# A change to a kernel

A Trainium2 kernel in raw Bass. Each change is traced through the code before it is run; then its result is given, and at the end why.

## The inputs

The reference program's inputs, by name, type and shape:

~~~text
x: float32 [16, 256, 2048]
ctx_4096: float32 [16, 256, 2048]
L0_xattn_Wq: float32 [512, 256]
L0_xattn_Wk: float32 [512, 256]
L0_xattn_Wv: float32 [512, 256]
L0_xattn_Wo: float32 [256, 512]
L0_xattn_bo: float32 [256]
L0_xattn_g: float32 [1, 256, 1]
L0_ffn_W_res: float32 [16, 2048]
L0_ffn_W_pre: float32 [4, 2048]
L0_ffn_W_post: float32 [4, 2048]
L0_ffn_H_res_base: float32 [4, 4]
L0_ffn_H_pre_base: float32 [4]
L0_ffn_H_post_base: float32 [4]
L0_ffn_gate: float32 [1]
L0_ffn_W_branch: float32 [512, 512]
~~~

## The kernel

This version passes the check below. Parts that the changes do not touch are left out, as marked.

~~~python
from contextlib import ExitStack
import concourse.bass as bass
from concourse import mybir
ALU = mybir.AluOpType
ACT = mybir.ActivationFunctionType
AX_X = mybir.AxisListType.X
F32 = mybir.dt.float32
F32R = mybir.dt.float32r
P = 128
BANK = 512
LN_EPS = 1e-5
NORM_FLOOR = 1e-12
STREAMS = 4
SINKHORN_ITERS = 50
SINKHORN_TAU = 0.1
# ... lines 16 to 22 stand in the diff
    def wait_ge(self, sem, value):
# ... lines 24 to 30 stand in the diff
    NT = N // P
    DT = HID // P
    HEADS = HID // DIM_HEAD
    NQ = N // BANK
    PER = NT // NQ
    COLS = N // STREAMS
    KT = COLS // P
    MAPS = w_maps_t.shape[1]
    RES = STREAMS * STREAMS
    TMAX = max(GROUPS) * CT
    FIRST = [sum(GROUPS[:n]) for n in range(len(GROUPS))]
    GROUP_OF = [n for n, size in enumerate(GROUPS) for _ in range(size)]
    SCALE = DIM_HEAD ** -0.5
    PAIRS = NT // 2
# ... lines 45 to 50 stand in the diff
        return keys_of(b) + [("Q", b, i) for i in range(STEPS)]
    order_of_places = [p for b in range(NB) for p in places_of(b)]
    place_ahead = dict(zip(order_of_places[1:], order_of_places))
    TAIL = ("T", NB)
    tasks = {}
    def put(place, *task):
        tasks.setdefault(place, []).append(task)
    for b in range(NB):
        keys = keys_of(b)
# ... lines 60 to 62 left out
        for i in range(NQ):
            put(keys[5 + i], "stat", b, i)
            put(keys[8 + 2 * i], "xmap", b, i)
        put(keys[9], "mean", b)
        put(keys[12], "center", b)
# ... lines 68 to 105 stand in the diff
            r, i = place[2:]
            if r >= 2 and i < 3:
                use_tb(place, "chain", b, r - 2, i)
# ... lines 109 to 118 left out
        else:
# ... lines 120 to 124 left out
            if i == 0:
                use_tb(place, "fg", b * FG + DT * NQ - 1)
            if 4 <= i < NT + 4:
                use_tb(place, "fg", b * FG + DT * NQ + i - 4)
# ... lines 129 to 134 stand in the diff
            return stack.enter_context(nc.sbuf_tensor(name, shape, dt))
        def sem(name):
            return stack.enter_context(nc.semaphore(name))
        s_const = sem("s_const")
# ... lines 139 to 145 stand in the diff
        s_wsum = sem("s_wsum")
        s_ctx = [sem(f"s_ctx{i}") for i in range(NQ)]
# ... lines 148 to 155 left out
        s_tb = sem("s_tb")
        s_tba = sem("s_tba")
# ... lines 158 to 175 left out
        s_rst = sem("s_rst")
# ... lines 177 to 179 left out
        s_wq = sem("s_wq")
        s_lgs = sem("s_lgs")
# ... lines 182 to 191 stand in the diff
        wb = sb("wb", [P, KT, COLS])
        wv = sb("wv", [P, CT, HID])
        wo = sb("wo", [P, DT, C])
        wmap = sb("wmap", [P, NT, MAPS])
        wsum = sb("wsum", [P, MAPS])
        ident = sb("ident", [P, P])
# ... lines 198 to 202 left out
        x_sb = [sb(f"x_sb{i}", [P, CT, N]) for i in range(2)]
# ... lines 204 to 208 left out
        chain_raw = sb("chain_raw", [P, C])
        chain_t = sb("chain_t", [P, C])
        chain_m = sb("chain_m", [P, P])
# ... lines 212 to 220 stand in the diff
        stats2 = sb("stats2", [P, CT, NQ, 6])
# ... lines 222 to 237 left out
        lg = sb("lg", [P, 2 * TMAX, MAPS])
        r2_all = sb("r2_all", [P, NB * CT])
# ... lines 240 to 248 stand in the diff
        kc_bank = stack.enter_context(nc.psum_tensor("kc_bank", [P, BANK], F32))
# ... lines 250 to 252 left out
        def kl_count(b, dt, i):
# ... lines 254 to 261 stand in the diff
            return slice(i * PER, (i + 1) * PER)
        def wait_read(w, n):
            name = tb_names[n]
            if name in SCALAR_READS:
# ... lines 266 to 271 stand in the diff
                (bo_heads[:], bo.rearrange("(a c) -> a c", a=1).broadcast_to([P, C])),
                (base_rows[:], base.rearrange("(a m) -> a m", a=1).broadcast_to([P, MAPS])),
# ... lines 274 to 282 left out
            def load_ctx(b, i):
# ... lines 284 to 287 left out
                nc.sync.dma_start(ctx_sb[b % 2][:, :, quarter(i)],
                                  ctx[b].rearrange("(t p) n -> p t n", p=P)[:, :, quarter(i)]).then_inc(s_ctx[i], 16)
            def load_ctxt(b, i):
                if b:
                    w.wait_ge(s_use, (b - 1) * FG + (DT - 1) * NQ + i + 1)
                nc.sync.dma_start(ctxt[:, quarter_tiles(i), :],
                                  ctx_t[b].rearrange("(t p) c -> p t c", p=P)[:, quarter_tiles(i), :]).then_inc(s_ctxt[i], 16)
            def load_x_t(b, i):
                if b:
                    w.wait_ge(s_xm, (b - 1) * NQ + i + 1)
                nc.sync.dma_start(x_tr[:, quarter_tiles(i), :],
                                  x_t[b].rearrange("(t p) c -> p t c", p=P)[:, quarter_tiles(i), :]).then_inc(s_xt[i], 16)
            def load_x(b, i):
                if b:
                    w.wait_ge(s_x[i], b * 16)
                if b >= 2:
                    w.wait_ge(s_spill[i], (b - 1) * 16)
                    w.wait_ge(s_rst, (b - 2) * NQ + i + 1)
                nc.sync.dma_start(x_sb[b % 2][:, :, quarter(i)],
# ... lines 307 to 313 stand in the diff
                    if task[0] == "load":
                        for i in range(NQ):
# ... lines 316 to 334 stand in the diff
                    load_ctx(0, 0)
# ... lines 336 to 344 left out
            for b in range(NB):
                for place in keys_of(b):
                    behind(place)
                for i in range(STEPS):
# ... lines 349 to 351 left out
                        spill(b, (i - 12) // 4)
# ... lines 353 to 359 stand in the diff
            w = Passed(e)
            def take_tb(*name):
                n = TB[name]
                if n >= 2:
                    wait_read(w, n - 2)
                return tb[n % 2]
# ... lines 366 to 379 left out
            def key_transpose(b, dt, i):
                n = b * FG + dt * NQ + i
                bank = take_tb("fg", n)
                w.wait_ge(s_kexp, kl_count(b, dt, i))
                w.wait_ge(s_const, 2)
                for j in range(PER):
                    at = (i * PER + j) * P
                    t = nc.tensor.transpose(bank[:, j * P:(j + 1) * P], k_exp[:, at:at + P], ident[:])
                t.then_inc(s_tb, 1)
            def key_context(b, dt, i):
# ... lines 390 to 396 left out
                w.wait_ge(s_tba, SCALAR_READS["fg", n])
# ... lines 398 to 402 left out
            def chain(b, dt, k):
                n = b * DT + dt
                bank = take_tb("chain", b, dt, k)
# ... lines 406 to 432 left out
            def query_transpose(b, i):
                n = b * FG + DT * NQ + i
                p = b * PAIRS + i // 2
                bank = take_tb("fg", n)
# ... lines 437 to 439 left out
                t.then_inc(s_tb, 1)
            def attention_out(b, i):
# ... lines 442 to 449 left out
                w.wait_ge(s_tba, SCALAR_READS["fg", n])
                w.wait_ge(s_tbv, VECTOR_READS["chain", b, DT - 1, 2])
# ... lines 452 to 455 left out
            def return_pair(b, p):
# ... lines 457 to 462 left out
                for ct in range(CT):
                    for j in range(2):
                        at = ct * 2 * P + j * P
# ... lines 466 to 471 left out
            def maps_of_x(b, q):
                w.wait_ge(s_xt[q], (b + 1) * 16)
                if q == 0:
                    w.wait_ge(s_small[4], 16)
                    w.wait_ge(s_lg, b)
# ... lines 477 to 482 left out
            def behind(place):
# ... lines 484 to 504 stand in the diff
            for nt in range(NT):
# ... lines 506 to 549 left out
        def vector_program(e):
            w = Passed(e)
            w.wait_ge(s_small[0], 16)
            nc.vector.tensor_scalar(bo_heads[:], bo_heads[:], 1.0 / HEADS, None, ALU.mult).then_inc(s_ready, 1)
            w.wait_ge(s_small[2], 16)
            nc.vector.tensor_scalar(gcol[:], gcol[:], float(C) ** 0.5, None, ALU.mult).then_inc(s_ready, 1)
# ... lines 556 to 569 left out
            def chain_bank(b, dt, k):
                n = b * DT + dt
                m = TB["chain", b, dt, k]
                bank = tb[m % 2]
# ... lines 574 to 627 left out
            def norm_rows(b):
                rows = slice(b * CT, (b + 1) * CT)
# ... lines 630 to 671 left out
            def query_subtract(b, i):
# ... lines 673 to 675 left out
                if p >= QB:
                    last = (p - QB) * 2 + 1
                    w.wait_ge(s_tb, TB["fg", last // NT * FG + DT * NQ + last % NT] + 1)
                nc.vector.tensor_tensor(q_sb[p % QB][:, i % 2, :].rearrange(heads, d=DIM_HEAD),
                                        big[i % 2].rearrange(heads, d=DIM_HEAD),
                                        qmax[:, i % 2, :].unsqueeze(2).broadcast_to([P, HEADS, DIM_HEAD]),
                                        ALU.subtract).then_inc(s_qsub, 1)
            def query_sum(b, p):
                n = b * PAIRS + p
                w.wait_ge(s_half, n + 1)
                nc.vector.tensor_reduce(qsum[:, p % 2, 0, :], qhalf[:], AX_X, ALU.add).then_inc(s_qsum, 1)
# ... lines 687 to 689 left out
                nc.vector.reciprocal(qsum[:, p % 2, 1, :], qsum[:, p % 2, 0, :]).then_inc(s_qsum, 1)
# ... lines 691 to 697 left out
            def residual_pair(b, p):
# ... lines 699 to 701 left out
                cols = slice(p * 2 * P, (p + 1) * 2 * P)
                for ct in range(CT):
                    nc.vector.scalar_tensor_tensor(
                        out=x_sb[b % 2][:, ct, cols], in0=kc_bank[:, ct * 2 * P:(ct + 1) * 2 * P], scalar=gcol[:, ct:ct + 1],
                        in1=x_sb[b % 2][:, ct, cols], op0=ALU.mult, op1=ALU.add).then_inc(s_res, 1)
# ... lines 707 to 712 left out
            def step(instruction):
                instruction.then_inc(s_skd, 1)
                skd[0] += 1
                w.wait_ge(s_skd, skd[0])
            def sinkhorn(gr):
                T = GROUPS[gr] * CT
                first = FIRST[gr]
                logit = slice(slot(first), slot(first) + T)
                tiles = slice(first * CT, first * CT + T)
                acts = gr * SK_ACTS
                skz, skp, skw, sku, skv, ska, skb, skr, bias, soft = (
# ... lines 724 to 731 left out
                def over_streams(v):
# ... lines 733 to 740 stand in the diff
                step(nc.vector.tensor_tensor(skp, skz, over_i(skr), ALU.subtract))
                yield
                w.wait_ge(s_ska, acts + 1)
                step(nc.vector.tensor_reduce(ska, skp, AX_X, ALU.add))
                yield
                w.wait_ge(s_ska, acts + 2)
# ... lines 747 to 752 left out
                w.wait_ge(s_ska, acts + 3)
                step(nc.vector.tensor_reduce(ska, by_column(skp), AX_X, ALU.add))
                yield
                w.wait_ge(s_ska, acts + 4)
# ... lines 757 to 763 left out
                while done < SINKHORN_ITERS:
                    w.wait_ge(s_ska, acts)
# ... lines 766 to 777 left out
                    w.wait_ge(s_ska, acts + 1)
                    step(nc.vector.tensor_tensor(sku, sku, skr, ALU.add))
                    yield
                    w.wait_ge(s_ska, acts + 2)
                    step(nc.vector.tensor_tensor(skv, skv, skr, ALU.add))
                    step(nc.vector.tensor_tensor(skw, skz, over_i(sku), ALU.add))
                    step(nc.vector.tensor_tensor(skw, skw, over_j(skv), ALU.add))
                    yield
# ... lines 786 to 844 stand in the diff
                        norm_rows(task[1])
                    elif task[0] == "logits":
# ... lines 847 to 851 left out
                    elif task[0] == "sink":
                        gr = task[1]
# ... lines 854 to 861 stand in the diff
                        place = ("A", b, r, i)
# ... lines 863 to 876 left out
                for i in range(STEPS):
# ... lines 878 to 891 left out
                    if b + 1 < NB and i in (17, 18, 22, 24):
                        key_max(b + 1, 0, (17, 18, 22, 24).index(i))
                    behind(place)
                if b + 1 < NB:
# ... lines 896 to 902 stand in the diff
                n = b * DT + dt
                w.wait_ge(s_kneg, n + 1)
                if n:
                    w.wait_ge(s_tb, TB["fg", b * FG + dt * NQ - NQ + i if dt else (b - 1) * FG + (DT - 1) * NQ + i] + 1)
# ... lines 907 to 909 left out
            def turn(k):
                n = TB["fg", k]
                w.wait_ge(s_tb, n + 1)
                if k >= 3:
                    w.wait_ge(s_use, k - 2)
                nc.scalar.copy(turned[k % 3][:], tb[n % 2][:]).then_inc(s_tba, 1)
            def query_exp(b, p):
                n = b * PAIRS + p
                w.wait_ge(s_qsub, 2 * n + 2)
                nc.scalar.activation(q_sb[n % QB][:], q_sb[n % QB][:], ACT.Exp).then_inc(s_qexp, 1)
# ... lines 920 to 930 left out
            def scale_pair(b, p):
# ... lines 932 to 935 left out
                    w.wait_ge(s_ret, n)
# ... lines 937 to 958 stand in the diff
                d = gr * SK_STEPS + 3
                function(skp, skp, ACT.Exp, d)
# ... lines 961 to 974 left out
                while done < SINKHORN_ITERS:
# ... lines 976 to 986 left out
                    function(skp, skw, ACT.Exp, d)
# ... lines 988 to 1031 stand in the diff
                        gr = task[1]
# ... lines 1033 to 1040 stand in the diff
                for r in range(DT):
                    for i in range(NQ):
# ... lines 1043 to 1065 left out
        def pool_program(e):
            w = Passed(e)
            nc.gpsimd.memset(ident[:], 0.0).then_inc(s_const, 1)
            w.wait_ge(s_const, 1)
            nc.gpsimd.affine_select(out=ident[:], in_=ident[:], compare_op=ALU.not_equal, fill=1.0, base=0,
                                    pattern=[[-1, P]], channel_multiplier=1).then_inc(s_const, 1)
            nc.gpsimd.memset(head_mask[:], 0.0).then_inc(s_const, 1)
            w.wait_ge(s_const, 3)
            nc.gpsimd.memset(head_mask[0:DIM_HEAD, 0:DIM_HEAD], SCALE).then_inc(s_const, 1)
            nc.gpsimd.memset(head_mask[DIM_HEAD:P, DIM_HEAD:P], SCALE).then_inc(s_const, 1)
            w.wait_ge(s_const, 5)
            nc.gpsimd.memset(chain_t[:], 1.0).then_inc(s_const, 1)
# ... lines 1078 to 1083 stand in the diff
                    rows = x_sb[b % 2][:, ct, :]
                    nc.gpsimd.tensor_scalar(rows, rows, neg_m1[:, ct:ct + 1], None, ALU.add).then_inc(s_cent, 1)
            def scale_wq(b):
                w.wait_ge(s_r1, b + 1)
                w.wait_ge(s_small[8], 16)
                if b:
# ... lines 1090 to 1095 stand in the diff
                w.wait_ge(s_qexp, n + 1)
                if n:
                    w.wait_ge(s_qsum, 2 * n - 1)
                nc.gpsimd.tensor_tensor(qhalf[:], exps[:, :, 0:DIM_HEAD // 2], exps[:, :, DIM_HEAD // 2:DIM_HEAD],
                                        ALU.add).then_inc(s_half, 1)
            def query_normalise(b, p):
# ... lines 1102 to 1105 left out
                nc.gpsimd.tensor_tensor(exps, exps,
                                        qsum[:, p % 2, 1, :].unsqueeze(2).broadcast_to([P, 2 * HEADS, DIM_HEAD]),
                                        ALU.mult).then_inc(s_qn, 1)
# ... lines 1109 to 1115 left out
            def behind(place):
                for task in tasks.get(place, ()):
                    b = task[1]
                    if task[0] == "norm":
# ... lines 1120 to 1122 left out
                        if b:
                            w.wait_ge(s_lg, b)
                        nc.gpsimd.tensor_tensor(rr[:], var2[:, 1, :], half_power[:], ALU.pow).then_inc(s_r2, 1)
# ... lines 1126 to 1131 stand in the diff
                        scale_wq(b)
            for b in range(NB):
# ... lines 1134 to 1147 left out
        def _(e):
            sync_program(e)
        @block.tensor
        def _(e):
            tensor_program(e)
        @block.vector
        def _(e):
            vector_program(e)
        @block.scalar
        def _(e):
            scalar_program(e)
        @block.gpsimd
        def _(e):
            pool_program(e)
def kernel(x, ctx_4096, L0_xattn_Wq, L0_xattn_Wk, L0_xattn_Wv, L0_xattn_Wo, L0_xattn_bo, L0_xattn_g, L0_ffn_W_res,
# ... lines 1163 to 1184 left out
    arrays, aps = {}, []
    for name, a in host.items():
        a = np.ascontiguousarray(a)
# ... lines 1188 to 1195 stand in the diff
~~~

## The check

Each version is built for the chip and then run in the instruction-level simulator with its race detector on. The run must end, and the outputs must be finite and agree with the reference within bounds. A version can fail by a data race, a semaphore race, a deadlock, NaN or inf, wrong values, a read of memory that it has not written, or a refusal by the build. The simulator fills memory that was never written with NaN and refuses most reads of bytes that still belong to an earlier tile.

## Change 1, to the kernel above

~~~diff
--- before.py
+++ after.py
@@ -16,7 +16,7 @@
 RMS_EPS = 1.1920929e-07
 DIM_HEAD = 64
 REFRESH = 10
-GROUPS = (4, 4, 4, 2, 2)
+GROUPS = (4, 4, 4, 3, 1)
 class Passed:
     def __init__(self, engine):
         self.engine, self.got = engine, {}
@@ -24,7 +24,7 @@
         if value > self.got.get(sem, 0):
             self.got[sem] = value
             self.engine.wait_ge(sem, value)
-def xattn_ffn(nc, x, ctx, ctx_t, x_t, wq_t, wk_t, wv_t, wo_t, bo, g, w_maps_t, base, gate, w_branch, x2_spill, out):
+def xattn_ffn(nc, x, ctx, ctx_t, x_t, wq_t, wk_t, wv_t, wo_t, bo, g, w_maps_t, base, gate, w_branch, streams, coef_rows, bias_rows, out):
     NB, C, N = x.shape
     HID = wq_t.shape[1]
     CT = C // P
@@ -45,6 +45,12 @@
     STEPS = NT + 9
     FG = DT * NQ + NT
     QB = 3
+    TOK = 24
+    PARTS = STREAMS + 1
+    ONES = TOK * PARTS
+    MIX_TILES = [[(FIRST[n] * C + at, min(TOK, size * C - at)) for at in range(0, size * C, TOK)]
+                 for n, size in enumerate(GROUPS)]
+    LOADS = 3
     def keys_of(b):
         return [(half, b, r, i) for r in range(DT) for half in "AB" for i in range(NQ)]
     def places_of(b):
@@ -68,38 +74,61 @@
         put(keys[18], "wq", b)
         if b + 1 < NB:
             put(keys[16], "load", b + 1)
+        if b:
+            put(keys[4], "pre", b - 1, 0)
+            put(keys[5], "pre", b - 1, 1)
+            put(keys[6], "pre", b - 1, 2)
+            for ct in range(CT):
+                for ph in range(6):
+                    put(keys[8 + 9 * ct + ph + (ph > 2)], "y", b - 1, ct, ph)
     put(TAIL, "norm", NB - 1)
     put(TAIL, "logits", NB - 1)
-    SINK = 5 + 2 * (SINKHORN_ITERS - 1) + 2 * 5 + 5
-    MIX = 12
-    for gr, size in enumerate(GROUPS):
-        sink = [("sink", gr)] * SINK
-        mix = [("mix", FIRST[gr] * CT + t, ph) for t in range(size * CT) for ph in range(MIX)]
-        if gr + 1 < len(GROUPS):
-            window = [p for b in range(FIRST[gr + 1], FIRST[gr + 1] + GROUPS[gr + 1]) for p in places_of(b)][4:]
-            if gr + 2 < len(GROUPS):
-                window += places_of(FIRST[gr + 2])[:4]
-        else:
-            window = [TAIL] * (len(sink) + len(mix))
-        early = min(len(window) - len(mix), len(window) * len(sink) // (len(sink) + len(mix)))
-        for n, task in enumerate(sink):
-            put(window[n * early // len(sink)], *task)
-        for n, task in enumerate(mix):
-            put(window[early + n * (len(window) - early) // len(mix)], *task)
+    for ph in range(3):
+        put(TAIL, "pre", NB - 1, ph)
+    for ct in range(CT):
+        for ph in range(6):
+            put(TAIL, "y", NB - 1, ct, ph)
+    SINK = 5 + 2 * (SINKHORN_ITERS - 1) + 2 * 5 + 3
+    def spread(items, window):
+        for n, task in enumerate(items):
+            put(window[n * len(window) // len(items)], *task)
+    starts = [order_of_places.index(keys_of(FIRST[gr] + GROUPS[gr])[4]) if gr + 1 < len(GROUPS) else len(order_of_places)
+              for gr in range(len(GROUPS))]
+    ends = [starts[gr] + (starts[gr + 1] - starts[gr]) * 3 // 5 for gr in range(len(GROUPS) - 1)]
+    mix_number = 0
+    mixes = []
+    for gr in range(len(GROUPS)):
+        mixes.append([("mix", mix_number + n) for n in range(len(MIX_TILES[gr]))])
+        mix_number += len(MIX_TILES[gr])
+    for gr in range(len(GROUPS) - 1):
+        spread([("sink", gr)] * SINK, order_of_places[starts[gr]:ends[gr]])
+        put(order_of_places[ends[gr]], "coefs", gr)
+        last = ends[gr + 1] if gr + 2 < len(GROUPS) else len(order_of_places)
+        some = order_of_places[ends[gr] + 3:last]
+        spread(mixes[gr][:len(some)], some)
+        for task in mixes[gr][len(some):]:
+            put(TAIL, *task)
+    for _ in range(SINK):
+        put(TAIL, "sink", len(GROUPS) - 1)
+    put(TAIL, "coefs", len(GROUPS) - 1)
+    for task in mixes[-1]:
+        put(TAIL, *task)
     TB = {}
     tb_at = {}
     SCALAR_READS, VECTOR_READS = {}, {}
     def use_tb(place, *name):
         TB[name] = len(TB)
         tb_at.setdefault(place, []).append(name)
-        mine = SCALAR_READS if name[0] in ("fg", "pre", "y") else VECTOR_READS
+        mine = SCALAR_READS if name[0] in ("fg", "pre", "y", "mix") else VECTOR_READS
         mine[name] = len(mine) + 1
     def use_tb_behind(place):
         for task in tasks.get(place, ()):
-            if task[0] == "mix" and task[2] == 3:
-                use_tb(place, "pre", task[1])
-            elif task[0] == "mix" and task[2] == 5:
-                use_tb(place, "y", task[1])
+            if task[0] == "y" and task[3] == 3:
+                use_tb(place, "pre", *task[1:3])
+            elif task[0] == "y" and task[3] == 5:
+                use_tb(place, "y", *task[1:3])
+            elif task[0] == "mix":
+                use_tb(place, "mix", task[1])
     for place in order_of_places:
         kind, b = place[0], place[1]
         if kind == "A":
@@ -129,6 +158,8 @@
             use_tb_behind(place)
     use_tb_behind(TAIL)
     tb_names = list(TB)
+    mix_tiles = [tile for tiles in MIX_TILES for tile in tiles]
+    group_of_mix = [n for n, tiles in enumerate(MIX_TILES) for _ in tiles]
     stack = ExitStack()
     with stack:
         def sb(name, shape, dt=F32):
@@ -139,7 +170,9 @@
         s_small = [sem(f"s_small{i}") for i in range(10)]
         s_x = [sem(f"s_x{i}") for i in range(NQ)]
         s_spill = [sem(f"s_spill{i}") for i in range(NQ)]
-        s_mixld = sem("s_mixld")
+        s_mixld = [sem(f"s_mixld{i}") for i in range(LOADS)]
+        s_coef = [sem(f"s_coef{i}") for i in range(2)]
+        s_yst = [sem(f"s_yst{i}") for i in range(CT)]
         s_out = [sem(f"s_out{i}") for i in range(2)]
         s_ready = sem("s_ready")
         s_sig = sem("s_sig")
@@ -182,10 +215,11 @@
         s_lg = sem("s_lg")
         s_skd = sem("s_skd")
         s_ska = sem("s_ska")
+        s_prd = sem("s_prd")
+        s_pre = sem("s_pre")
         s_xpa = sem("s_xpa")
         s_xp = sem("s_xp")
-        s_ma = sem("s_ma")
-        s_md = sem("s_md")
+        s_blk = sem("s_blk")
         wk = sb("wk", [P, CT, HID])
         wq = sb("wq", [P, CT, HID])
         wqs = sb("wqs", [P, CT, HID])
@@ -212,9 +246,13 @@
         merged = sb("merged", [P, DT, C])
         q_sb = [sb(f"q_sb{i}", [P, 2, HID]) for i in range(QB)]
         on = [sb(f"on{i}", [P, C]) for i in range(2)]
-        y_sb = sb("y_sb", [P, COLS])
+        x_pre = sb("x_pre", [P, COLS])
         pre_t = sb("pre_t", [P, COLS])
-        mix_ld = sb("mix_ld", [P, N])
+        y_sb = [sb(f"y_sb{i}", [P, COLS]) for i in range(CT)]
+        mix_ld = [sb(f"mix_ld{i}", [P, COLS]) for i in range(LOADS)]
+        mix_co = [sb(f"mix_co{i}", [P, STREAMS]) for i in range(LOADS)]
+        mix_w = [sb(f"mix_w{i}", [P, TOK, STREAMS]) for i in range(LOADS)]
+        mix_mask = sb("mix_mask", [P, TOK])
         mix_out = [sb(f"mix_out{i}", [P, COLS]) for i in range(2)]
         squares = sb("squares", [P, C], mybir.dt.bfloat16)
         stats1 = sb("stats1", [P, CT, NQ, 6])
@@ -240,9 +278,12 @@
         nmur_all = sb("nmur_all", [P, NB * CT])
         m1_all = sb("m1_all", [P, NB * CT])
         skz_all, skp_all, skw_all = (sb(n, [P, TMAX, STREAMS, STREAMS]) for n in ("skz", "skp", "skw"))
-        sku_all, skv_all, ska_all, skb_all, skr_all, pre_all, post_all, bias_all = (
-            sb(n, [P, TMAX, STREAMS]) for n in ("sku", "skv", "ska", "skb", "skr", "pre", "post", "bias"))
+        sku_all, skv_all, ska_all, skb_all, skr_all, bias_all = (
+            sb(n, [P, TMAX, STREAMS]) for n in ("sku", "skv", "ska", "skb", "skr", "bias"))
+        coef_all = sb("coef", [P, TMAX, PARTS, STREAMS])
         soft_all = sb("soft", [P, TMAX, 2])
+        pre = sb("pre", [P, CT, STREAMS])
+        pre_s = sb("pre_s", [P, CT, 2])
         big_t = stack.enter_context(nc.psum_tensor("big", [P, 4, BANK], F32))
         big = [big_t[:, i, :] for i in range(4)]
         tb = [stack.enter_context(nc.psum_tensor(f"tb{i}", [P, BANK], F32)) for i in range(2)]
@@ -254,8 +295,6 @@
             return (b * DT + dt) * NQ + i + 1
         def slot(b):
             return GROUP_OF[b] % 2 * TMAX + (b - FIRST[GROUP_OF[b]]) * CT
-        def tile_in_group(tile):
-            return tile - FIRST[GROUP_OF[tile // CT]] * CT
         def quarter(i):
             return slice(i * BANK, (i + 1) * BANK)
         def quarter_tiles(i):
@@ -266,6 +305,10 @@
                 w.wait_ge(s_tba, SCALAR_READS[name])
             else:
                 w.wait_ge(s_tbv, VECTOR_READS[name])
+        SK_ACTS = 5 + 3 * -(-(SINKHORN_ITERS - 1) // REFRESH) + 1
+        CONSTS = 11
+        SK_STEPS = 3 + 1 + 4 + 1 + 3 + sum(
+            6 * min(REFRESH, SINKHORN_ITERS - d) - 1 + 4 for d in range(1, SINKHORN_ITERS, REFRESH)) + 7 + 5
         def sync_program(e):
             w = Passed(e)
             small = [
@@ -307,7 +350,7 @@
                                   x[b].rearrange("(t p) n -> p t n", p=P)[:, :, quarter(i)]).then_inc(s_x[i], 16)
             def spill(b, i):
                 w.wait_ge(s_res, (b * PAIRS + 2 * i + 2) * CT)
-                nc.sync.dma_start(x2_spill[b].rearrange("(t p) n -> p t n", p=P)[:, :, quarter(i)],
+                nc.sync.dma_start(streams[b * C:(b + 1) * C, i, :].rearrange("(t p) n -> p t n", p=P),
                                   x_sb[b % 2][:, :, quarter(i)]).then_inc(s_spill[i], 16)
             def behind(place):
                 for task in tasks.get(place, ()):
@@ -316,19 +359,59 @@
                             load_x(task[1], i)
                             load_x_t(task[1], i)
                             load_ctx(task[1], i)
+                    elif task[0] == "y" and task[3] == 5:
+                        b, ct = task[1:3]
+                        w.wait_ge(s_tba, SCALAR_READS["y", b, ct])
+                        nc.sync.dma_start(streams[b * C + ct * P:b * C + (ct + 1) * P, STREAMS, :], y_sb[ct][:]).then_inc(
+                            s_yst[ct], 16)
+                    elif task[0] == "coefs":
+                        store_coefs(task[1])
+                        for n, gr in enumerate(group_of_mix):
+                            if gr == task[1] and mix_tiles[n][0] - FIRST[gr] * C < 2 * TOK:
+                                load_mix(n)
                     elif task[0] == "mix":
-                        tile, ph = task[1:]
-                        b, ct = tile // CT, tile % CT
-                        if ph == 0:
-                            for i in range(NQ):
-                                w.wait_ge(s_spill[i], (b + 1) * 16)
-                            w.wait_ge(s_md, tile * 16)
-                            nc.sync.dma_start(mix_ld[:], x2_spill[b, ct * P:(ct + 1) * P, :]).then_inc(s_mixld, 16)
-                        if ph >= 8:
-                            i = ph - 8
-                            w.wait_ge(s_md, tile * 16 + 4 * i + 4)
-                            nc.sync.dma_start(out[b, ct * P:(ct + 1) * P, i * COLS:(i + 1) * COLS],
-                                              mix_out[i % 2][:]).then_inc(s_out[i % 2], 16)
+                        n = task[1]
+                        if n + 2 < len(mix_tiles) and group_of_mix[n + 2] == group_of_mix[n]:
+                            load_mix(n + 2)
+                        store_mix(n)
+            def store_coefs(gr):
+                tokens = slice(FIRST[gr] * C, (FIRST[gr] + GROUPS[gr]) * C)
+                T = GROUPS[gr] * CT
+                w.wait_ge(s_skd, (gr + 1) * SK_STEPS)
+                if gr:
+                    for i in range(2):
+                        w.wait_ge(s_coef[i], gr * 16)
+                nc.sync.dma_start(coef_rows[tokens].rearrange("(t p) s i -> p t s i", p=P), coef_all[:, 0:T]).then_inc(
+                    s_coef[0], 16)
+                nc.sync.dma_start(bias_rows[tokens].rearrange("(t p) i -> p t i", p=P), bias_all[:, 0:T]).then_inc(
+                    s_coef[1], 16)
+            def load_mix(n):
+                first, count = mix_tiles[n]
+                gr = group_of_mix[n]
+                k = n % LOADS
+                b = (first + count - 1) // C
+                for i in range(NQ):
+                    w.wait_ge(s_spill[i], (b + 1) * 16)
+                for ct in range(CT):
+                    w.wait_ge(s_yst[ct], (b + 1) * 16)
+                for i in range(2):
+                    w.wait_ge(s_coef[i], (gr + 1) * 16)
+                if n >= LOADS:
+                    w.wait_ge(s_tb, TB["mix", n - LOADS] + 1)
+                else:
+                    w.wait_ge(s_const, CONSTS)
+                tokens = slice(first, first + count)
+                nc.sync.dma_start(mix_ld[k][0:count * PARTS, :], streams[tokens].rearrange("c s n -> (c s) n")).then_inc(
+                    s_mixld[k], 16)
+                nc.sync.dma_start(mix_co[k][0:count * PARTS, :], coef_rows[tokens].rearrange("c s i -> (c s) i")).then_inc(
+                    s_mixld[k], 16)
+                nc.sync.dma_start(mix_w[k][ONES:ONES + 1, 0:count, :], bias_rows[tokens].rearrange("(a c) i -> a c i", a=1)
+                                  ).then_inc(s_mixld[k], 16)
+            def store_mix(n):
+                first, count = mix_tiles[n]
+                w.wait_ge(s_tba, SCALAR_READS["mix", n])
+                nc.sync.dma_start(out[first:first + count].rearrange("c i n -> (c i) n"),
+                                  mix_out[n % 2][0:count * STREAMS, :]).then_inc(s_out[n % 2], 16)
             first = 7
             for i in [first, *[k for k in range(len(small)) if k != first]]:
                 if i == first:
@@ -353,7 +436,7 @@
                     behind(("Q", b, i))
             behind(TAIL)
             for i in range(2):
-                w.wait_ge(s_out[i], NB * CT * 2 * 16)
+                w.wait_ge(s_out[i], (len(mix_tiles) + 1 - i) // 2 * 16)
             for i in range(NQ):
                 w.wait_ge(s_spill[i], NB * 16)
         def tensor_program(e):
@@ -484,21 +567,31 @@
                 for task in tasks.get(place, ()):
                     if task[0] == "xmap":
                         maps_of_x(*task[1:])
-                    elif task[0] == "mix" and task[2] == 3:
-                        tile = task[1]
-                        bank = take_tb("pre", tile)
-                        w.wait_ge(s_xp, (tile + 1) * 3)
+                    elif task[0] == "y" and task[3] == 3:
+                        b, ct = task[1:3]
+                        bank = take_tb("pre", b, ct)
+                        w.wait_ge(s_xp, (b * CT + ct + 1) * 3)
                         for j in range(KT):
-                            t = nc.tensor.transpose(bank[:, j * P:(j + 1) * P], y_sb[:, j * P:(j + 1) * P], ident[:])
+                            t = nc.tensor.transpose(bank[:, j * P:(j + 1) * P], x_pre[:, j * P:(j + 1) * P], ident[:])
                         t.then_inc(s_tb, 1)
-                    elif task[0] == "mix" and task[2] == 5:
-                        tile = task[1]
-                        bank = take_tb("y", tile)
+                    elif task[0] == "y" and task[3] == 5:
+                        b, ct = task[1:3]
+                        bank = take_tb("y", b, ct)
                         w.wait_ge(s_small[9], 16)
-                        w.wait_ge(s_tba, SCALAR_READS["pre", tile])
+                        w.wait_ge(s_tba, SCALAR_READS["pre", b, ct])
                         for k in range(KT):
                             t = nc.tensor.matmul(bank[:], pre_t[:, k * P:(k + 1) * P], wb[:, k, :], start=k == 0,
                                                  stop=k == KT - 1)
+                        t.then_inc(s_tb, 1)
+                    elif task[0] == "mix":
+                        n = task[1]
+                        k = n % LOADS
+                        count = mix_tiles[n][1]
+                        bank = take_tb("mix", n)
+                        w.wait_ge(s_mixld[k], (n // LOADS + 1) * 48)
+                        w.wait_ge(s_blk, n + 1)
+                        weights = mix_w[k][0:ONES + 1, 0:count, :].rearrange("p c i -> p (c i)")
+                        t = nc.tensor.matmul(bank[0:count * STREAMS, :], weights, mix_ld[k][0:ONES + 1, :], start=True, stop=True)
                         t.then_inc(s_tb, 1)
             w.wait_ge(s_const, 6)
             w.wait_ge(s_small[4], 16)
@@ -733,8 +826,8 @@
                     return v.unsqueeze(2).broadcast_to([P, T, STREAMS])
                 w.wait_ge(s_lg, first + GROUPS[gr])
                 if gr:
-                    w.wait_ge(s_ma, first * CT * STREAMS)
-                    w.wait_ge(s_xpa, first * CT)
+                    for i in range(2):
+                        w.wait_ge(s_coef[i], gr * 16)
                 step(nc.vector.tensor_scalar(skz.rearrange("p t i j -> p t (i j)"), lg[:, logit, 0:RES],
                                              1.0 / SINKHORN_TAU, None, ALU.mult))
                 step(nc.vector.tensor_reduce(skr, skz, AX_X, ALU.max))
@@ -786,59 +879,60 @@
                     acts += 3
                 w.wait_ge(s_ska, acts)
                 flat = skp.rearrange("p t i j -> p t (i j)")
+                mixed = coef_all[:, 0:T, 0:STREAMS, :]
+                kept = coef_all[:, 0:T].rearrange("p t s i -> p t (s i)")[:, :, 0:RES:STREAMS + 1]
+                post = coef_all[:, 0:T, STREAMS, :]
                 diagonal = flat[:, :, 0:RES:STREAMS + 1]
                 step(nc.vector.tensor_scalar(flat, flat, gates[:, 2:3], None, ALU.mult))
                 step(nc.vector.tensor_scalar(diagonal, diagonal, gates[:, 3:4], None, ALU.add))
                 step(nc.vector.tensor_reduce(skr, skp, AX_X, ALU.add))
-                step(nc.vector.tensor_tensor(flat, flat, r2_all[:, tiles].unsqueeze(2).broadcast_to([P, T, RES]), ALU.mult))
-                step(nc.vector.tensor_scalar(diagonal, diagonal, 1.0, None, ALU.add))
+                step(nc.vector.tensor_tensor(mixed, skp.rearrange("p t i j -> p t j i"),
+                                             r2_all[:, tiles].unsqueeze(2).unsqueeze(3).broadcast_to([P, T, STREAMS, STREAMS]),
+                                             ALU.mult))
+                step(nc.vector.tensor_scalar(kept, kept, 1.0, None, ALU.add))
                 step(nc.vector.tensor_tensor(skr, skr, over_streams(nmur_all[:, tiles]), ALU.mult))
                 step(nc.vector.tensor_tensor(bias, skr, over_streams(m1_all[:, tiles]), ALU.add))
                 yield
-                for k, target in enumerate((pre_all[:, 0:T], post_all[:, 0:T])):
-                    cols = slice(RES + k * STREAMS, RES + (k + 1) * STREAMS)
-                    step(nc.vector.tensor_reduce(soft[:, :, 0], lg[:, logit, cols], AX_X, ALU.max))
-                    step(nc.vector.tensor_tensor(target, lg[:, logit, cols], over_streams(soft[:, :, 0]), ALU.subtract))
-                    yield
-                    w.wait_ge(s_ska, acts + 1 + k)
-                    step(nc.vector.tensor_reduce(soft[:, :, 0], target, AX_X, ALU.add))
-                    step(nc.vector.reciprocal(soft[:, :, 1], soft[:, :, 0]))
-                    step(nc.vector.tensor_tensor(target, target, over_streams(soft[:, :, 1]), ALU.mult))
-                    if k == 0:
-                        step(nc.vector.tensor_tensor(target, target, over_streams(r2_all[:, tiles]), ALU.mult))
-                    yield
+                cols = slice(RES + STREAMS, RES + 2 * STREAMS)
+                step(nc.vector.tensor_reduce(soft[:, :, 0], lg[:, logit, cols], AX_X, ALU.max))
+                step(nc.vector.tensor_tensor(post, lg[:, logit, cols], over_streams(soft[:, :, 0]), ALU.subtract))
+                yield
+                w.wait_ge(s_ska, acts + 1)
+                step(nc.vector.tensor_reduce(soft[:, :, 0], post, AX_X, ALU.add))
+                step(nc.vector.reciprocal(soft[:, :, 1], soft[:, :, 0]))
+                step(nc.vector.tensor_tensor(post, post, over_streams(soft[:, :, 1]), ALU.mult))
+                yield
+            def pre_weights(b, ph):
+                tiles = slice(b * CT, (b + 1) * CT)
+                source = lg[:, slot(b):slot(b) + CT, RES:RES + STREAMS]
+                def wide(v):
+                    return v.unsqueeze(2).broadcast_to([P, CT, STREAMS])
+                if ph == 0:
+                    w.wait_ge(s_lg, b + 1)
+                    if b:
+                        w.wait_ge(s_xp, b * CT * 3)
+                        w.wait_ge(s_xpa, b * CT)
+                    nc.vector.tensor_reduce(pre_s[:, :, 0], source, AX_X, ALU.max).then_inc(s_prd, 1)
+                    w.wait_ge(s_prd, 6 * b + 1)
+                    nc.vector.tensor_tensor(pre[:], source, wide(pre_s[:, :, 0]), ALU.subtract).then_inc(s_prd, 1)
+                elif ph == 1:
+                    w.wait_ge(s_pre, b + 1)
+                    nc.vector.tensor_reduce(pre_s[:, :, 0], pre[:], AX_X, ALU.add).then_inc(s_prd, 1)
+                    w.wait_ge(s_prd, 6 * b + 3)
+                    nc.vector.reciprocal(pre_s[:, :, 1], pre_s[:, :, 0]).then_inc(s_prd, 1)
+                else:
+                    w.wait_ge(s_prd, 6 * b + 4)
+                    nc.vector.tensor_tensor(pre[:], pre[:], wide(pre_s[:, :, 1]), ALU.mult).then_inc(s_prd, 1)
+                    w.wait_ge(s_prd, 6 * b + 5)
+                    nc.vector.tensor_tensor(pre[:], pre[:], wide(r2_all[:, tiles]), ALU.mult).then_inc(s_prd, 1)
             running = {}
-            def add_stream(tile, i, j):
-                t = tile_in_group(tile)
-                w.wait_ge(s_ma, tile * STREAMS + i + 1)
-                w.wait_ge(s_md, tile * 16 + 4 * i + j - 1)
+            def add_stream(b, ct, j):
+                n = b * CT + ct
+                w.wait_ge(s_xpa, n + 1)
+                w.wait_ge(s_xp, n * 3 + j - 1)
                 nc.vector.scalar_tensor_tensor(
-                    out=mix_out[i % 2][:], in0=mix_ld[:, j * COLS:(j + 1) * COLS], scalar=skp_all[:, t, i, j:j + 1],
-                    in1=mix_out[i % 2][:], op0=ALU.mult, op1=ALU.add).then_inc(s_md, 1)
-            def add_y(tile, i):
-                t = tile_in_group(tile)
-                w.wait_ge(s_tba, SCALAR_READS["y", tile])
-                w.wait_ge(s_md, tile * 16 + 4 * i + 3)
-                nc.vector.scalar_tensor_tensor(
-                    out=mix_out[i % 2][:], in0=y_sb[:], scalar=post_all[:, t, i:i + 1], in1=mix_out[i % 2][:],
-                    op0=ALU.mult, op1=ALU.add).then_inc(s_md, 1)
-            def mix(tile, ph):
-                t = tile_in_group(tile)
-                if ph == 2:
-                    for j in range(1, STREAMS):
-                        w.wait_ge(s_xpa, tile + 1)
-                        w.wait_ge(s_xp, tile * 3 + j - 1)
-                        nc.vector.scalar_tensor_tensor(
-                            out=y_sb[:], in0=mix_ld[:, j * COLS:(j + 1) * COLS], scalar=pre_all[:, t, j:j + 1], in1=y_sb[:],
-                            op0=ALU.mult, op1=ALU.add).then_inc(s_xp, 1)
-                elif 5 <= ph <= 7:
-                    add_stream(tile, 0, ph - 4)
-                elif ph == 8:
-                    add_y(tile, 0)
-                elif ph >= 9:
-                    for j in range(1, STREAMS):
-                        add_stream(tile, ph - 8, j)
-                    add_y(tile, ph - 8)
+                    out=x_pre[:], in0=x_sb[b % 2][:, ct, quarter(j)], scalar=pre[:, ct, j:j + 1], in1=x_pre[:],
+                    op0=ALU.mult, op1=ALU.add).then_inc(s_xp, 1)
             def behind(place):
                 for task in tasks.get(place, ()):
                     if task[0] == "norm":
@@ -854,8 +948,13 @@
                         if gr not in running:
                             running[gr] = sinkhorn(gr)
                         next(running[gr], None)
-                    elif task[0] == "mix":
-                        mix(*task[1:])
+                    elif task[0] == "pre":
+                        pre_weights(*task[1:])
+                    elif task[0] == "y" and task[3] == 1:
+                        add_stream(task[1], task[2], 1)
+                    elif task[0] == "y" and task[3] == 2:
+                        add_stream(task[1], task[2], 2)
+                        add_stream(task[1], task[2], 3)
             for b in range(NB):
                 for r in range(DT):
                     for i in range(NQ):
@@ -896,7 +995,6 @@
                     key_max_all(b + 1, 0)
             read_banks(order_of_places[-1])
             behind(TAIL)
-        SK_ACTS = 5 + 3 * -(-(SINKHORN_ITERS - 1) // REFRESH) + 2
         def scalar_program(e):
             w = Passed(e)
             def key_exp(b, dt, i):
@@ -937,22 +1035,34 @@
                 for j in range(2):
                     nc.scalar.activation(on[j][:], big[2 + k][:, j * C:(j + 1) * C], ACT.Copy,
                                          scale=nrm[:, k, 2, j:j + 1]).then_inc(s_scl, 1)
-            def pre_out(tile):
-                n = TB["pre", tile]
+            def start_pre(b, ct):
+                n = b * CT + ct
+                w.wait_ge(s_prd, 6 * b + 6)
+                if n:
+                    w.wait_ge(s_tb, TB["pre", (n - 1) // CT, (n - 1) % CT] + 1)
+                nc.scalar.activation(x_pre[:], x_sb[b % 2][:, ct, quarter(0)], ACT.Identity, bias=nmur_all[:, n:n + 1],
+                                     scale=pre[:, ct, 0:1]).then_inc(s_xpa, 1)
+            def pre_out(b, ct):
+                n = TB["pre", b, ct]
                 w.wait_ge(s_tb, n + 1)
-                if tile:
-                    w.wait_ge(s_tb, TB["y", tile - 1] + 1)
                 nc.scalar.copy(pre_t[:], tb[n % 2][:]).then_inc(s_tba, 1)
-            def y_out(tile):
-                n = TB["y", tile]
+            def y_out(b, ct):
+                n = TB["y", b, ct]
                 w.wait_ge(s_tb, n + 1)
-                nc.scalar.copy(y_sb[:], tb[n % 2][:]).then_inc(s_tba, 1)
-            SK_STEPS = 3 + 1 + 4 + 1 + 3 + sum(
-                6 * min(REFRESH, SINKHORN_ITERS - d) - 1 + 4 for d in range(1, SINKHORN_ITERS, REFRESH)) + 7 + 11
+                if b:
+                    w.wait_ge(s_yst[ct], b * 16)
+                nc.scalar.copy(y_sb[ct][:], tb[n % 2][:]).then_inc(s_tba, 1)
+            def mix_bank(n):
+                m = TB["mix", n]
+                rows = mix_tiles[n][1] * STREAMS
+                w.wait_ge(s_tb, m + 1)
+                if n >= 2:
+                    w.wait_ge(s_out[n % 2], n // 2 * 16)
+                nc.scalar.copy(mix_out[n % 2][0:rows, :], tb[m % 2][0:rows, :]).then_inc(s_tba, 1)
             def sinkhorn(gr):
                 T = GROUPS[gr] * CT
-                skp, skw, ska, skb, skr, pre, post = (
-                    a[:, 0:T] for a in (skp_all, skw_all, ska_all, skb_all, skr_all, pre_all, post_all))
+                skp, skw, ska, skb, skr = (a[:, 0:T] for a in (skp_all, skw_all, ska_all, skb_all, skr_all))
+                post = coef_all[:, 0:T, STREAMS, :]
                 def function(target, source, func, count):
                     w.wait_ge(s_skd, count)
                     nc.scalar.activation(target, source, func).then_inc(s_ska, 1)
@@ -988,44 +1098,10 @@
                     yield
                 yield
                 d += 9
-                function(pre, pre, ACT.Exp, d)
-                yield
-                yield
-                d += 6
                 function(post, post, ACT.Exp, d)
                 yield
                 yield
             running = {}
-            def steps_through(tile):
-                return (GROUP_OF[tile // CT] + 1) * SK_STEPS
-            def start_output(tile, i):
-                t = tile_in_group(tile)
-                stored = tile * 2 + i // 2
-                if stored:
-                    w.wait_ge(s_out[i % 2], stored * 16)
-                w.wait_ge(s_mixld, (tile + 1) * 16)
-                w.wait_ge(s_skd, steps_through(tile))
-                nc.scalar.activation(mix_out[i % 2][:], mix_ld[:, 0:COLS], ACT.Identity, bias=bias_all[:, t, i:i + 1],
-                                     scale=skp_all[:, t, i, 0:1]).then_inc(s_ma, 1)
-            def mix(tile, ph):
-                t = tile_in_group(tile)
-                if ph == 2:
-                    w.wait_ge(s_mixld, (tile + 1) * 16)
-                    w.wait_ge(s_skd, steps_through(tile))
-                    if tile:
-                        w.wait_ge(s_md, tile * 16)
-                    nc.scalar.activation(y_sb[:], mix_ld[:, 0:COLS], ACT.Identity, bias=nmur_all[:, tile:tile + 1],
-                                         scale=pre_all[:, t, 0:1]).then_inc(s_xpa, 1)
-                elif ph == 3:
-                    pre_out(tile)
-                elif ph == 4:
-                    start_output(tile, 0)
-                elif ph == 5:
-                    y_out(tile)
-                elif ph == 7:
-                    start_output(tile, 1)
-                elif ph in (9, 10):
-                    start_output(tile, ph - 7)
             def behind(place):
                 for task in tasks.get(place, ()):
                     if task[0] == "sink":
@@ -1033,8 +1109,18 @@
                         if gr not in running:
                             running[gr] = sinkhorn(gr)
                         next(running[gr], None)
+                    elif task[0] == "pre" and task[2] == 0:
+                        b = task[1]
+                        w.wait_ge(s_prd, 6 * b + 2)
+                        nc.scalar.activation(pre[:], pre[:], ACT.Exp).then_inc(s_pre, 1)
+                    elif task[0] == "y" and task[3] == 0:
+                        start_pre(*task[1:3])
+                    elif task[0] == "y" and task[3] == 3:
+                        pre_out(*task[1:3])
+                    elif task[0] == "y" and task[3] == 5:
+                        y_out(*task[1:3])
                     elif task[0] == "mix":
-                        mix(*task[1:])
+                        mix_bank(task[1])
             w.wait_ge(s_small[3], 16)
             nc.scalar.activation(gates[:, 1:2], gates[:, 0:1], ACT.Exp, scale=-1.0).then_inc(s_sig, 1)
             for b in range(NB):
@@ -1078,6 +1164,18 @@
             w.wait_ge(s_const, 6)
             nc.gpsimd.memset(half_power[:], -0.5).then_inc(s_const, 1)
             w.wait_ge(s_const, 7)
+            nc.gpsimd.memset(mix_mask[:], 1.0).then_inc(s_const, 1)
+            w.wait_ge(s_const, 8)
+            nc.gpsimd.affine_select(out=mix_mask[:], in_=mix_mask[:], compare_op=ALU.is_ge, fill=0.0, base=0,
+                                    pattern=[[-PARTS, TOK]], channel_multiplier=1).then_inc(s_const, 1)
+            w.wait_ge(s_const, 9)
+            nc.gpsimd.affine_select(out=mix_mask[:], in_=mix_mask[:], compare_op=ALU.is_ge, fill=0.0, base=PARTS - 1,
+                                    pattern=[[PARTS, TOK]], channel_multiplier=-1).then_inc(s_const, 1)
+            for k in range(LOADS):
+                w.wait_ge(s_const, 10)
+                last = nc.gpsimd.memset(mix_ld[k][:], 1.0)
+            last.then_inc(s_const, 1)
+            w.wait_ge(s_const, 11)
             def center(b):
                 w.wait_ge(s_st, 7 * b + 6)
                 for ct in range(CT):
@@ -1090,6 +1188,12 @@
                     w.wait_ge(s_ql, b * NT)
                 for ct in range(CT):
                     nc.gpsimd.tensor_scalar(wqs[:, ct, :], wq[:, ct, :], r1[:, ct:ct + 1], None, ALU.mult).then_inc(s_wq, 1)
+            def mix_matrix(n):
+                k = n % LOADS
+                w.wait_ge(s_mixld[k], (n // LOADS + 1) * 48)
+                nc.gpsimd.tensor_tensor(mix_w[k][0:ONES, :, :], mix_mask[0:ONES, :].unsqueeze(2).broadcast_to([ONES, TOK, STREAMS]),
+                                        mix_co[k][0:ONES, :].unsqueeze(1).broadcast_to([ONES, TOK, STREAMS]),
+                                        ALU.mult).then_inc(s_blk, 1)
             def query_half(b, p):
                 n = b * PAIRS + p
                 exps = q_sb[n % QB].rearrange("p t (h d) -> p (t h) d", d=DIM_HEAD)
@@ -1126,6 +1230,8 @@
                     elif task[0] == "mean":
                         w.wait_ge(s_st, 7 * b + 7)
                         nc.gpsimd.tensor_tensor(r1[:], var1[:], half_power[:], ALU.pow).then_inc(s_r1, 1)
+                    elif task[0] == "mix":
+                        mix_matrix(task[1])
                     elif task[0] == "center":
                         center(b)
                     elif task[0] == "wq":
@@ -1188,8 +1294,12 @@
         arrays[f"in_{name}"] = a
         aps.append(nc.dram_tensor(f"in_{name}", a.shape, mybir.dt.from_np(a.dtype), kind="ExternalInput").ap())
     shape = tuple(x.shape)
-    aps.append(nc.dram_tensor("ln_spill", shape, F32, kind="Internal").ap())
-    aps.append(nc.dram_tensor("out_0", shape, F32, kind="ExternalOutput").ap())
+    tokens, cols = shape[0] * shape[1], shape[2] // STREAMS
+    for name, dims in (("streams", (tokens, STREAMS + 1, cols)), ("coef_rows", (tokens, STREAMS + 1, STREAMS)),
+                       ("bias_rows", (tokens, STREAMS))):
+        aps.append(nc.dram_tensor(name, dims, F32, kind="Internal").ap())
+    out = nc.dram_tensor("out_0", shape, F32, kind="ExternalOutput").ap()
+    aps.append(out.rearrange("b c (i n) -> (b c) i n", i=STREAMS))
     xattn_ffn(nc, *aps)
     r = run_bass_kernel_spmd(nc, [arrays], core_ids=[0])
     return r.results[0]["out_0"]
~~~

### Trace

1. The diff in order.
 - GROUPS becomes (4,4,4,3,1), and x2_spill is replaced by streams, coef_rows and bias_rows.
 - TOK=24, PARTS=5, ONES=120, MIX_TILES and LOADS=3 are new.
 - Tasks "pre" and "y" for batch b-1 go at keys[4..6] and keys[8+9*ct+ph+(ph>2)] of batch b. "sink", "coefs" and "mix" are spread anew.
 - tb users become "pre", "y" (by b, ct) and "mix".
 - s_mixld, s_coef, s_yst, s_prd, s_pre and s_blk are new or reshaped; s_ma and s_md go.
 - Buffers x_pre, y_sb[ct], mix_ld/mix_co/mix_w (three each), mix_mask, coef_all, pre and pre_s are new.
 - Sync gains store_coefs, load_mix and store_mix. Tensor gets the mix matmul.
 - Vector reshapes the sinkhorn tail and gets pre_weights and add_stream. Scalar gets start_pre, pre_out, y_out and mix_bank. Pool gets the mask and mix_matrix.

2. Sizes. residual_pair slices kc_bank at `ct * 2 * P:(ct + 1) * 2 * P` inside 512 columns, so CT is at most 2; C = 256 with CT = 2 fits every printed shape. STREAMS = 4 and a COLS-wide tb bank of 512 give N = 2048, NQ = 4. GROUPS sums to 16, so NB = 16. keys_of(b) has DT*8 entries; the largest new index is 8+9+5+1 = 23.

3. Sinkhorn counts. The vector tail drops the first target's six steps and keeps five, so 7+11 becomes 7+5, matching SK_STEPS. Scalar loses one Exp, matching SK_ACTS ending in +1. `d += 9` equals 7 tail steps plus the max and the subtract. Two yields fewer turns SINK's trailing 5 into 3. These agree.

4. s_const. The increments run ident 1, 2; head_mask 3, 4, 5; chain_t 6; half_power 7; mix_mask 8, 9, 10; the last mix_ld memset 11. CONSTS = 11 matches. Only the third mix_ld memset increments, but each Q7 core takes its instructions in order and completion needs all eight cores, so 11 covers all three.

5. Is mix_co read unwritten? mix_matrix reads `mix_co[k][0:ONES, :]`, 120 rows, while load_mix writes count*5. Group 0 has 1024 tokens, hence 42 tiles of 24 and one of 16. Tiles n = 0, 1, 2 are full, so each slot has all 120 rows written first. Later short tiles meet stale finite values times a mask of 0. Row 120 of mix_ld stays 1.0, since count*PARTS never exceeds 120. Row 120 of mix_w comes by DMA for exactly the columns the matmul reads. This is closed by the tile order.

6. s_mixld[k] gets three increments of 16 per round, and both readers wait for (n//3+1)*48. The next round on slot k starts only after `w.wait_ge(s_tb, TB["mix", n - LOADS] + 1)`; that matmul itself waited for 48 and for s_blk. No partial sums from two rounds mix. The matmul is K = 121, M = 96, N = 512: one bank, start partition 0.

7. Output counts: 43*3+32+11 = 172 tiles, 86 per s_out. The final waits (172+1)//2 and 172//2 are both 86. mix_bank waits n//2*16 before reusing mix_out[n%2]. Consistent.

8. The pre stage moves its reads. Before, the pre sum read mix_ld, which sync had loaded from the spill. Now start_pre reads `x_sb[b % 2][:, ct, quarter(0)]`, and add_stream reads `in0=x_sb[b % 2][:, ct, quarter(j)]`, j = 1..3. The next writer of that buffer needs checking: load_x. At batch b, `put(keys[16], "load", b + 1)` loads x_sb[(b+1) % 2], the same buffer as x_sb[(b-1) % 2], which y for b-1 reads.

9. By hand for b = 1. Task y(0, ct=0) has phases at keys 8, 9, 10, 12, 13, 14. Task y(0, ct=1) has phases at 17, 18, 19, 21, 22, 23. Sync, in its program:
 - keys[14]: `w.wait_ge(s_tba, SCALAR_READS["y", b, ct])` for y(0,0). So ct = 0's reads of x_sb[0] are finished.
 - keys[16]: load(2). load_x(2, 0) waits s_x[0] >= 32, s_spill[0] >= 16 and s_rst >= 1, then writes x_sb[0][:, :, 0:512], both ct.
 - keys[23]: only here does sync wait for y(0,1).
 Scalar's start_pre(0, 1) at keys[17] reads x_sb[0][:, 1, 0:512]; vector reads quarters 1 to 3 at keys[18] and keys[19].

10. Does some wait order the load behind those reads? The reads increment s_xpa and s_xp, and load_x names neither. s_x[0] = 32 is the arrival of earlier loads. s_spill[0] = 16 is the DMA of the finished residual, which pre does not gate. The producer of s_rst stands in omitted lines; its name and its place beside s_res suggest statistics of the residual. The threshold (b-2)*NQ+i+1 = 1 asks only for batch 0's first quarter. pre_weights uses r2_all and waits s_lg for that batch, which would follow such statistics, so s_rst would come before pre, not after it.

11. Could intermediate loads give the order? In the loop load_x_t(2, 0) waits `s_xm >= (b - 1) * NQ + i + 1` = 5, tensor's xmap(1, 0) at keys[8]; the others sit at keys[10], [12], [14]. All precede keys[17]. load_ctx has omitted lines, but load_x(2, 0) is issued before any load_ctx of that task, so it is unprotected by them. Conversely, do the reads wait for the load? No: start_pre waits s_prd and s_tb only. Nothing orders either side.

12. The same holds at a middle trip, b = 8: load(9) into x_sb[1] at keys[16], y(7,1) reading x_sb[1] at keys[17..19]. It stops at b = 14, the last with a "load" task. At b = 15 none follows, and the TAIL y tasks are safe.

13. Remaining places. y_sb[ct] is guarded by `s_yst[ct]` before rewriting. x_pre is guarded by s_tb of the previous pre transpose. pre is guarded by s_xp and s_xpa at ph 0. pre_t's next write waits for a pre transpose that stands in tensor order behind the previous y matmul. coef_all is guarded by s_coef before the next group. No cycle appears: each phase waits only on earlier phases.

14. Weighing. One fault stands: load_x of batch b+1 overwrites x_sb[(b-1)%2] with no wait on the ct = 1 pre reads of batch b-1. It is present on every schedule as an unordered pair, from b = 1, before any group reaches its mix. Wrong values could follow if the load really lands first, but the race detector would be expected to report the pair first. The residual doubt is the omitted producer of s_rst. The forecast is a data race on x_sb between sync's load and the scalar or vector read.

Verdict before the run: it fails with a data race (chance of passing: 7 in 100).

### Result

The version failed with a data race.

~~~text
RaceCondition: Single-core race (core 0)
WRITE(x_sb0) without proper synchronization with prior op READ(x_sb0) which is Activation instruction #106, but this WRITE is only synchronized with Activation instructions through #104. The current op is SDMA packets on HWDGE queue of SP (qSPDynamicHW) engines 0,1,2,3,4,5,6,7,8,9,10,11,12,13,14,15 (#47 on engine 0).
Prior Instruction I-20863 : ACT Activation out=[dt.float32@x_pre_set:[[512, 128], [1, 512]]] in=[dt.float32@x_sb0_set+2048:[[4096, 128], [1, 512]], dt.float32@nmur_all_set+1:[[32, 128], [1, 1]], dt.float32@pre_set+4:[[8, 128], [1, 1]], 0] func=ActivationFunctionType.Identity  update:S[s_xpa]++1
Current Instruction I-124 :  SP DMACopy wait:S[s_rst]>=1 out=[dt.float32@x_sb0_set:[[4096, 128], [2048, 2], [1, 512]]] in=[dt.float32@in_x_set+1048576:[[2048, 128], [262144, 2], [1, 512]]] queue=qSPDynamicHW mode=Copy oob_is_err=True cce_op=AluOpType.bypass single_packet=False ant_dge_precooked=True  update:S[s_x0]+=16
Prior Instruction Traceback:
  File 
~~~

## Trying a fix

Step 9 found it: batch 2's load into x_sb0 waits s_rst>=1, while start_pre(0, 1), Activation #106, reads x_sb0 from element 2048. load_x must count both pre readers; issuing it at keys[20], behind their places, keeps those waits backward. The traceback is cut.

~~~diff
--- before.py
+++ after.py
@@ -74,5 +74,5 @@
         put(keys[18], "wq", b)
         if b + 1 < NB:
-            put(keys[16], "load", b + 1)
+            put(keys[20], "load", b + 1)
         if b:
             put(keys[4], "pre", b - 1, 0)
@@ -347,4 +347,6 @@
                     w.wait_ge(s_spill[i], (b - 1) * 16)
                     w.wait_ge(s_rst, (b - 2) * NQ + i + 1)
+                    w.wait_ge(s_xpa, (b - 1) * CT)
+                    w.wait_ge(s_xp, (b - 1) * CT * 3)
                 nc.sync.dma_start(x_sb[b % 2][:, :, quarter(i)],
                                   x[b].rearrange("(t p) n -> p t n", p=P)[:, :, quarter(i)]).then_inc(s_x[i], 16)
~~~

Through batch b-2 there are (b-1)*CT increments of s_xpa and three times as many of s_xp, so every pre read of the buffer precedes its load. Those reads stand at places up to keys[19], before the moved load, so no cycle is expected. Buffer space is unchanged. The risk left is a later fault that the early stop hid, perhaps in the mix loads or their semaphores; a pass is likelier. Chance of passing: 77 in 100.

The patched version passed the check.

The run confirms that the two waits with the load at `keys[20]` close the race; the patched version was not run on a chip. It cures the fault. "load_x must count both pre readers" is too strong: each tile's adds wait on `s_xpa`, so the `s_xp` wait alone covers both, and the `s_xpa` wait is redundant. The load gives up its earlier issue. The move was not run alone.

## Why change 1 failed

A load into a reused buffer must wait for every engine's reads of the old batch, directly or through another engine's waits; the overview page of the Trainium skill says that engines run in parallel and synchronize only through semaphores. Before the change the mix read its own copy in `mix_ld`, so `load_x`'s `s_spill` wait covered the DMA that took the data out of `x_sb`.

A chip would be harmed: the DMA can land batch 2 before ct 1 of batch 0 is read, giving wrong values.

The trace in hindsight. Steps 8 to 11 decided it, and they hold. Step 14 left scalar or vector open; the message names the scalar reader, and the vector pairs were not the ones reported.

Recounted: 172 tiles, 86 per `s_out`, `s_xm` 5, SINK's 3 and the tail's 5 steps hold.

Step 10 rested on left-out lines for what raises `s_rst`, and guessed from "its place beside s_res", whose declaration is not printed. The first result settles that doubt: `s_rst` does not order the read. Step 13's "No cycle appears" was asserted rather than traced; the patched version ran to its end, with its load moved and its waits added.

To carry over. When a change adds a read of a reused buffer, list the waits of the load that refills that buffer and check that they order the load after every new read, directly or through another engine's waits. Check as well that no wait closes a cycle at the place where the load is issued.
